# A change to a kernel

A Trainium2 kernel in Tile. Each change is traced through the code before it is run; then its result is given, and at the end why.

## The inputs

The reference program's inputs, by name, type and shape:

~~~text
x: float32 [1, 4096, 512]
ctx_1024: float32 [1, 3202, 512]
itok_BxS2_4_31999: int32 [1, 3202]
ctxb_2048x64: float32 [1, 3202, 64]
L0_xattn_A: float32 [64, 64]
L0_xattn_Bmat: float32 [512, 64]
L0_xattn_Cmat: float32 [64, 512]
L0_xattn_W_in: float32 [512, 512]
L0_xattn_b_in: float32 [512]
L0_xattn_W_qkv: float32 [1536, 512]
L0_xattn_b_qkv: float32 [1536]
L0_xattn_W_o: float32 [512, 512]
L0_xattn_b_o: float32 [512]
L0_xattn_W_prog: float32 [512, 64]
L0_xattn_b_prog: float32 [512]
L0_xattn_g1: float32 [512]
L0_xattn_beta1: float32 [512]
L0_xattn_g2: float32 [512]
L0_xattn_beta2: float32 [512]
~~~

## The kernel

This version passes the check below. Parts that the changes do not touch are left out, as marked.

~~~python
from contextlib import ExitStack
import concourse.bass as bass
import concourse.tile as tile
from concourse import mybir
from concourse.masks import make_identity
from concourse._compat import with_exitstack
F32 = mybir.dt.float32
BF16 = mybir.dt.bfloat16
I32 = mybir.dt.int32
AF = mybir.ActivationFunctionType
ALU = mybir.AluOpType
AX = mybir.AxisListType
PSUM = bass.MemoryType.PSUM
DRAM = bass.MemoryType.DRAM
T, S2, H, NH, HD, NS = 4096, 3202, 512, 8, 64, 64
P = 128
NC = H // P
NCH = 26
CK = 124
NDC = NCH // 2
GC = 4
QB = 512
NQB = T // QB
NT = QB // P
QU = QB // 2
LAG = 3
EPS = 1e-5
L = 16
WARM = 8
NCK = T // L // 2
TOL = 2.0**-21
def keys(c):
    return CK if c < GC else CK - 1
def key0(c):
    return c * (CK - 1) + min(c, GC)
@with_exitstack
def xattn_ssm_kernel(
    ctx: ExitStack,
    tc: tile.TileContext,
    x: bass.AP,
    ctx_in: bass.AP,
    ctxb: bass.AP,
    at: bass.AP,
    bmat: bass.AP,
    cmat: bass.AP,
    w_in: bass.AP,
    b_in: bass.AP,
    wqkv_t: bass.AP,
    b_qkv: bass.AP,
    wo_t: bass.AP,
    b_o: bass.AP,
    wprog_t: bass.AP,
    b_prog: bass.AP,
    g1: bass.AP,
    beta1: bass.AP,
    g2: bass.AP,
    beta2: bass.AP,
    out: bass.AP,
):
    nc = tc.nc
    dram = ctx.enter_context(tc.tile_pool(name="dram", bufs=1, space=DRAM))
    x1d = dram.tile([T, H], F32, name="x1d")
    kd = dram.tile([NC, NDC, P, 2 * CK], F32, name="kd")
    vd = dram.tile([NC, NDC, CK, 2, P], F32, name="vd")
    const = ctx.enter_context(tc.tile_pool(name="const", bufs=1))
    u = const.tile([P, L, NCK], F32, name="u")
    ident = const.tile([P, P], F32, name="ident")
    make_identity(nc, ident)
    ones = const.tile([P, HD], F32, name="ones")
    nc.vector.memset(ones, 1.0)
    neg_half = const.tile([P, 1], F32, name="neg_half")
    nc.gpsimd.memset(neg_half, -0.5)
    g1s = const.tile([P, NC], F32, name="g1s")
    be1s = const.tile([P, NC], F32, name="be1s")
# ... lines 75 to 82 stand in the diff
    modb = const.tile([P, H], F32, name="modb")
    a_t = const.tile([P, P], F32, name="a_t")
    nc.vector.memset(a_t, 0.0)
    actx = ctx.enter_context(ExitStack())
    kv = actx.enter_context(tc.tile_pool(name="kv", bufs=1))
# ... lines 88 to 108 stand in the diff
            return xh
        return scaled if later else scaled()
    def transposes(pool, tag, xh, n, name):
        tp = pool.tile([P, NC, P], F32, tag=tag, name=f"tp_{name}")
        for c in range(NC):
            nc.tensor.transpose(
# ... lines 115 to 296 stand in the diff
            xn = xnp.tile([P, NC, QU], F32, tag="xn", name=f"xn_{Q}_{half}")
            xns.append(xn)
            for t in range(NT // 2):
                r = Q * QB + half * QU + t * P
                xt = xp_.tile([P, H], F32, tag="x", name=f"x_{r}", bufs=3)
                nc.sync.dma_start(xt, x[r : r + P, :])
                yield False
                scaled = normalize(xt, P, f"x{r}", later=True)
                yield False
                yield False
                xh = scaled()
                yield False
                tp = transposes(ps_m, "m", xh, P, f"x{r}")
                yield True
                nc.scalar.copy(xn[:, :, t * P : (t + 1) * P], tp)
                yield False
                yield False
        for hp in range(NC):
            pq = ps_m.tile([P, 512], F32, tag="m", name=f"pq_{Q}_{hp}")
            for half in range(2):
                for i in range(NC):
                    nc.tensor.matmul(
                        pq[:, half * QU : (half + 1) * QU],
                        wq[:, i, hp * P : (hp + 1) * P],
                        xns[half][:, i, :],
                        start=(i == 0),
                        stop=(i == NC - 1),
                    )
            yield True
            t = qp.tile([P, QB], F32, tag="q", name=f"q_{Q}_{hp}")
            nc.scalar.activation(
                t, pq, AF.Identity, bias=bias[:, hp : hp + 1], scale=HD**-0.5
# ... lines 329 to 334 stand in the diff
        for b in range(2):
            for a in range(2):
                r = slice(a * HD, (a + 1) * HD)
                nc.tensor.matmul(
                    s[:n, a, b, :],
                    kts[(*w["at"][:2], c)][r, b * n : (b + 1) * n],
                    q[r],
                    start=True,
                    stop=True,
                )
        t = sp_.tile([CK, 2, 2, QU], F32, tag="s", name=f"p_{w['name']}_{c}")
        w["s"][c] = t
        w["ps"] = s
        nc.scalar.copy(t[:n], s[:n])
    def running(w, c):
        n, s = keys(2 * c), w["ps"]
        if c == 0:
            w["top"] = w["s"][0]
            return
        before = w["top"]
        if c == 1:
            w["top"] = accp.tile([CK, 2, 2, QU], F32, tag="top", name=f"top_{w['name']}")
        nc.vector.tensor_tensor(w["top"][:n], s[:n], before[:n], ALU.max)
    def maximum(w):
        m = small.tile([P, 2, 2], F32, tag="m", name=f"m_{w['name']}")
        tps = []
        for t in range(2):
            tp = ps_m.tile([P, 2, 2, CK], F32, tag="m", name=f"tt_{w['name']}_{t}")
            tps.append(tp)
            for a in range(2):
                for b in range(2):
                    nc.tensor.transpose(
                        tp[:, a, b, :],
                        w["top"][:, a, b, t * P : (t + 1) * P],
                        ident[:CK, :CK],
                    )
        yield
        for t in range(2):
            nc.vector.tensor_reduce(
                m[:, t, :], tps[t].rearrange("p a b k -> p a (b k)"), AX.X, ALU.max
            )
        yield
        mb = ps_b.tile([P, 2, QU], F32, tag="b", name=f"mb_{w['name']}")
        w["mb"] = mb
        for t in range(2):
            for a in range(2):
                nc.tensor.transpose(
                    mb[:CK, a, t * P : (t + 1) * P],
                    m[:, t, a : a + 1].to_broadcast([P, CK]),
                    ident,
                )
    def subtract(w, c):
        n, t = keys(2 * c), w["s"][c]
        nc.vector.tensor_tensor(
            t[:n],
            t[:n],
            w["mb"][:n].unsqueeze(2).to_broadcast([n, 2, 2, QU]),
            ALU.subtract,
        )
    def weights(w, c):
        n, t = keys(2 * c), w["s"][c]
        nc.scalar.activation(t[:n], t[:n], AF.Exp)
        if w["last"] and c in PE_SUMS:
            return
        before = w.get("acc")
        if before is None:
            w["acc"] = t
            return
        if c == 1:
            w["acc"] = accp.tile([CK, 2, 2, QU], F32, tag="acc", name=f"acc_{w['name']}")
        nc.gpsimd.tensor_tensor(w["acc"][:n], t[:n], before[:n], ALU.add)
    def product(w, c):
        n, t = keys(2 * c), w["s"].pop(c)
        if c == 0:
            w["po"] = ps_o.tile([P, 2, QU], F32, tag="o", name=f"po_{w['name']}")
        for b in range(2):
            for a in range(2):
                nc.tensor.matmul(
                    w["po"][a * HD : (a + 1) * HD, 0, :],
                    vts[(*w["at"][:2], c)][:n, b, a * HD : (a + 1) * HD],
                    t[:n, a, b, :],
                    start=(c == 0 and b == 0),
                    stop=(c == NDC - 1 and b == 1),
                )
        if w["last"] and c in PE_SUMS:
            if c == PE_SUMS[0]:
                w["pd"] = ps_m.tile([P, 512], F32, tag="m", name=f"pd_{w['name']}")
            sums(w["pd"], t, n, c == PE_SUMS[0], False)
    def sums(pd, t, n, start, stop):
        for b in range(2):
            for a in range(2):
                nc.tensor.matmul(
                    pd[a * HD : (a + 1) * HD, :QU],
                    ones[:n],
# ... lines 429 to 432 left out
    def finish_last(w):
        Q, hp, half = w["at"]
        o = o_t[Q, hp][:, half * QU : (half + 1) * QU]
        nc.scalar.copy(o, w["po"][:, 0, :])
        sums(w["pd"], w["acc"], CK, False, True)
        rd = op.tile([P, QU], F32, tag="rd", name="rd_last", bufs=1)
# ... lines 439 to 442 left out
        nc.vector.tensor_tensor(o, o, rd, ALU.mult)
    def finish(w):
        Q, hp, half = w["at"]
        name = w["name"]
        if half == 0:
            o_t[Q, hp] = op.tile([P, QB], F32, tag="o", name=f"o_{Q}_{hp}")
        o = o_t[Q, hp][:, half * QU : (half + 1) * QU]
        nc.scalar.copy(o, w["po"][:, 0, :])
        acc = w["acc"]
        both = accp.tile([CK, 2, QU], F32, tag="both", name=f"both_{name}", bufs=1)
        nc.gpsimd.tensor_tensor(both, acc[:, :, 0, :], acc[:, :, 1, :], ALU.add)
        yield False
        yield False
        pd = ps_m.tile([P, 2, 2, CK], F32, tag="m", name=f"pd_{name}")
        for t in range(2):
            for a in range(2):
                nc.tensor.transpose(
                    pd[:, t, a, :], both[:, a, t * P : (t + 1) * P], ident[:CK, :CK]
                )
        yield True
        rd = small.tile([P, 2, 2], F32, tag="rd", name=f"rd_{name}")
        nc.vector.tensor_reduce(rd, pd, AX.X, ALU.add)
        nc.vector.reciprocal(rd, rd)
        wide = op.tile([P, 2, 2, HD], F32, tag="rd", name=f"wide_{name}", bufs=1)
        nc.scalar.copy(wide, rd.unsqueeze(3).to_broadcast([P, 2, 2, HD]))
        yield False
        yield False
        rb = ps_m.tile([P, 512], F32, tag="m", name=f"rb_{name}")
        for t in range(2):
            nc.tensor.transpose(
                rb[:, t * P : (t + 1) * P],
                wide[:, t].rearrange("p a d -> p (a d)"),
                ident,
            )
        yield True
        nc.vector.tensor_tensor(o, o, rb[:, :QU], ALU.mult)
        yield False
    def project(Q, tiles=range(NT), pools=None):
        xp, n_x, n_t = pools or (xp_, 3, 1)
        for t in tiles:
            r = Q * QB + t * P
            xt = xp.tile([P, H], F32, tag="x", name=f"xr_{r}", bufs=n_x)
            nc.sync.dma_start(xt, x[r : r + P, :])
            yield False
            nc.gpsimd.tensor_tensor(xt, xt, rowb, ALU.add)
            pa = ps_m.tile([P, H], F32, tag="m", name=f"pa_{r}")
            for c in range(NC):
                nc.tensor.matmul(
                    pa,
                    o_t[Q, c][:, t * P : (t + 1) * P],
                    wo[:, c, :],
                    start=(c == 0),
                    stop=(c == NC - 1),
                )
            yield True
            x1 = xp.tile([P, H], F32, tag="x1", name=f"x1_{r}")
            nc.vector.tensor_tensor(x1, pa, xt, ALU.add)
            scaled = normalize(x1, P, f"y{r}", later=True)
            xs = x1
            if Q == NQB - 1:
                nc.gpsimd.tensor_tensor(xt, x1, modb, ALU.add)
                xs = xt
            yield False
            yield False
            yield False
            xh = scaled()
            yield False
            nc.sync.dma_start(x1d[r : r + P, :], xs)
            tp = transposes(ps_m, "m", xh, P, f"y{r}")
            yield True
            xn = xp.tile([P, NC, P], F32, tag="xn2", name=f"xn2_{r}", bufs=n_t)
            nc.scalar.copy(xn, tp)
            yield False
            yield False
            half, c0 = divmod(r // L, NCK)
            hs = slice(half * NS, (half + 1) * NS)
            pu = ps_m.tile([P, P], F32, tag="m", name=f"pu_{r}")
            for c in range(NC):
                nc.tensor.matmul(
                    pu[hs], wc[:, c, :], xn[:, c, :], start=(c == 0), stop=(c == NC - 1)
                )
            yield True
            nc.vector.tensor_scalar(
                u[hs, :, c0 : c0 + P // L].rearrange("s j c -> s c j"),
                pu[hs].rearrange("s (c j) -> s c j", j=L),
                bu[hs],
                None,
                ALU.add,
            )
            yield False
    kts, vts = {}, {}
    def load_k(i, c):
        Q, hp, half = units[i]
        if half == 0:
            t = kp.tile([P, 2 * CK], F32, tag="k", name=f"k_{Q}_{hp}_{c}")
            n = 2 * keys(2 * c)
            nc.sync.dma_start(t[:, :n], kd[hp, c, :, :n])
            kts[Q, hp, c] = t
    def load_v(i, c):
        Q, hp, half = units[i]
        if half == 0:
            t = kp.tile([CK, 2, P], F32, tag="v", name=f"v_{Q}_{hp}_{c}")
            n = keys(2 * c)
            nc.sync.dma_start(t[:n], vd[hp, c, :n])
            vts[Q, hp, c] = t
    units = [(Q, hp, half) for Q in range(NQB) for hp in range(NC) for half in range(2)]
    steps = [(i, c) for i in range(len(units)) for c in range(NDC)]
    AHEAD = 4
    PE_SUMS = range(2, NDC, 2)
    ws, first, rest = {}, [], []
    held = {}
    def at(k):
        if 0 <= k < len(steps):
            return ws[steps[k][0]], steps[k][1]
    def background(more=True):
        for k, g in enumerate((first, rest)):
            for again in range(2):
                if not g or not (more or held.get(k)):
                    break
                was = held.get(k)
                held[k] = next(g[0], None)
                if held[k] is None:
                    g.pop(0)
# ... lines 566 to 573 stand in the diff
        for g in range(len(steps) + NDC + LAG + 2):
            b = g - NDC - LAG
            if g + AHEAD < len(steps):
                load_k(*steps[g + AHEAD])
            if 0 <= b + AHEAD < len(steps):
                load_v(*steps[b + AHEAD])
            if g < len(steps):
                i, c = steps[g]
                Q, hp, half = units[i]
                if c == 0:
                    ws[i] = dict(
                        name=f"{Q}_{hp}_{half}", at=units[i], s={}, last=i == len(units) - 1,
                        q=qt[Q, hp][:, half * QU : (half + 1) * QU],
                    )
                    if (hp, half) == (1, 1) and Q + 1 < NQB:
                        rest.append(queries(Q + 1))
            now, prev, sub, exp, mul = at(g), at(g - 1), at(b), at(b - 1), at(b - 2)
            ends = {k: at(g - k)[0] for k in (1, 2, 3) if at(g - k) and at(g - k)[1] == NDC - 1}
            if 3 in ends and sub:
                subtract(*sub)
            if prev:
                running(*prev)
            if exp:
                weights(*exp)
            if now:
                scores(*now)
            if 3 not in ends and sub:
                subtract(*sub)
            if 2 in ends:
                next(ends[2]["max"])
            if mul:
                product(*mul)
                if mul[0]["last"] and mul[1] == NDC - 1:
                    finish_last(mul[0])
                elif mul[1] == NDC - 1:
                    first.append(finish(mul[0]))
                    if mul[0]["at"][1:] == (NC - 1, 1):
                        rest.insert(0, project(mul[0]["at"][0]))
            if 3 in ends:
                next(ends[3]["max"], None)
            background(more=1 not in ends)
            if 1 in ends:
                ends[1]["max"] = maximum(ends[1])
                next(ends[1]["max"])
        while first or rest:
            background()
    lctx.close()
    tp_ = ctx.enter_context(tc.tile_pool(name="tp_", bufs=1))
    x1r = x1d.rearrange("(v c j) o -> v j c o", v=2, j=L)
    outr = out.rearrange("(v c j) o -> v j c o", v=2, j=L)
    done = (NQB - 1) * QB // L - NCK
    rows = {}
    def fetch(v, j, c0, c1, name):
        if (v, j) not in rows or c0 == 0:
            rows[v, j] = tp_.tile([P, H], F32, tag="row", name=f"row_{name}_{v}_{j}", bufs=2 * L)
        t = rows[v, j][c0:c1]
        nc.sync.dma_start(t, x1r[v, j, c0:c1])
        if c0 == 0:
            nc.gpsimd.tensor_tensor(t, t, modb[:c1], ALU.add)
    tails = [project(NQB - 1, (t,), (tp_, NT, NT)) for t in range(NT)]
    for g in tails:
        next(g)
    for j in range(L):
        fetch(0, j, 0, NCK, "c")
        fetch(1, j, 0, done, "c")
    while tails:
        for g in list(tails):
            if next(g, None) is None:
                tails.remove(g)
    for j in range(L):
        fetch(1, j, done, NCK, "c")
    sp = tp_
    c2 = sp.tile([P, H], F32, name="c2")
    for k in (0, NS):
        nc.scalar.dma_start(c2[k : k + NS], cmat)
    a_half = sp.tile([P, P], F32, name="a_half")
    nc.vector.tensor_scalar(a_half, a_t, 0.5, None, ALU.mult)
    thp = ctx.enter_context(tc.tile_pool(name="thp", bufs=2))
    ps_z = ctx.enter_context(tc.tile_pool(name="ps_z", bufs=3, space=PSUM))
    ps_y = ctx.enter_context(tc.tile_pool(name="ps_y", bufs=3, space=PSUM))
# ... lines 654 to 656 left out
    nc.vector.tensor_copy(us[NS:, 0:1], u[:NS, L - 1, NCK - 1 :])
# ... lines 658 to 660 left out
    def move(dst, t):
        nc.vector.tensor_copy(dst[:, 1:], t[:, : NCK - 1])
        nc.vector.tensor_copy(dst[NS:, 0:1], t[:NS, NCK - 1 :])
    def sweep(first, start, name, each=None):
        banks = {}
        for j in range(first, L):
            q = j // 4
            if q not in banks:
                z = ps_z.tile([P, 4, NCK], F32, tag="z", name=f"z_{name}_{q}")
                if q:
                    nc.tensor.matmul(
                        z, a_t, u[:, 4 * q - 1 : 4 * q + 3, :], start=True, stop=True
                    )
                else:
                    nc.tensor.matmul(z[:, 0, :], a_t, us, start=True, stop=True)
                    nc.tensor.matmul(
                        z[:, 1:, :], a_t, u[:, :3, :], start=False, stop=True,
# ... lines 678 to 681 left out
            before = h[:, j - 1, :] if j > first else start
# ... lines 683 to 686 left out
            th = thp.tile([P, NCK], F32, tag="th", name=f"th_{name}_{j}")
            nc.scalar.activation(th, zj, AF.Tanh, scale=0.5)
            nc.vector.scalar_tensor_tensor(h[:, j, :], th, 1.0, zj, ALU.add, ALU.mult)
            if each is not None:
                each(j)
    def output(j, name):
        s = thp.tile([P, NCK], F32, tag="st", name=f"st_{name}_{j}")
        nc.vector.scalar_tensor_tensor(s, h[:, j, :], 0.5, u[:, j, :], ALU.mult, ALU.add)
        pys = []
        for v in range(2):
            r = slice(v * NS, (v + 1) * NS)
            py = ps_y.tile([P, H], F32, tag="y", name=f"py_{name}_{j}_{v}")
            pys.append(py)
            nc.tensor.matmul(py, s[r], c2[r], start=True, stop=True)
        for v, py in enumerate(pys):
            y = rows[v, j]
            nc.vector.tensor_tensor(y, py, y, ALU.add)
# ... lines 704 to 712 left out
    nc.vector.tensor_reduce(
        top, h[:, L - 1, :], AX.X, ALU.max, apply_absolute_value=True
    )
    nc.vector.tensor_scalar(top, top, TOL, None, ALU.mult)
# ... lines 717 to 720 left out
    nc.vector.tensor_scalar(df, df, -1.0, None, ALU.mult)
    nc.vector.tensor_scalar(df, df, top, None, ALU.is_le)
    nc.vector.tensor_tensor(ok, ok, df, ALU.mult)
    bad = sp.tile([P, 1], F32, name="bad")
    nc.vector.tensor_reduce(bad, ok, AX.X, ALU.add, negate=True)
    nc.vector.tensor_scalar(bad, bad, float(NCK), None, ALU.add)
    pbad = ps_y.tile([P, H], F32, tag="y", name="pbad")
    nc.tensor.matmul(pbad[0:1, 0:1], bad, ones[:, 0:1], start=True, stop=True)
# ... lines 729 to 743 left out
_INS = [
# ... lines 745 to 751 left out
    (_L + "b_in", _columns),
    (_L + "W_qkv", lambda a: a.T),
    (_L + "b_qkv", _columns),
    (_L + "W_o", lambda a: a.T),
    (_L + "b_o", None),
    (_L + "W_prog", lambda a: a.T),
    (_L + "b_prog", lambda a: a.reshape(1, -1)),
    (_L + "g1", _columns),
    (_L + "beta1", _columns),
    (_L + "g2", _columns),
    (_L + "beta2", _columns),
]
def kernel(**inputs):
# ... lines 765 to 767 left out
    from concourse import mybir as _mybir
    from concourse.bass_utils import run_bass_kernel_spmd as _run
    nc = _bacc.Bacc("TRN2", target_bir_lowering=False, num_devices=1)
    arrays, args = {}, []
    for name, lay in _INS:
# ... lines 773 to 775 left out
        args.append(
            nc.dram_tensor(
                f"in_{name}_dram", a.shape, _mybir.dt.from_np(a.dtype), kind="ExternalInput"
            ).ap()
        )
    args.append(nc.dram_tensor("out_dram", (T, H), F32, kind="ExternalOutput").ap())
# ... lines 782 to 784 left out
    return r.results[0]["out_dram"].reshape(1, T, H)
~~~

## The check

Each version is built for the chip and then run in the instruction-level simulator with its race detector on. The run must end, and the outputs must be finite and agree with the reference within bounds. A version can fail by a data race, a semaphore race, a deadlock, NaN or inf, wrong values, a read of memory that it has not written, or a refusal by the build. The simulator fills memory that was never written with NaN and refuses most reads of bytes that still belong to an earlier tile. Tile gives a tile its slot at its first write; tiles of one tag take their slots in the order in which the code first writes them, while other ready work may be reordered; a deadlock over slots is found when the kernel is built.

## Change 1, to the kernel above

~~~diff
--- before.py
+++ after.py
@@ -75,8 +75,6 @@
     g2s = const.tile([P, NC], F32, name="g2s")
     be2s = const.tile([P, NC], F32, name="be2s")
     bqkv = const.tile([P, 3 * NC], F32, name="bqkv")
-    for t, src in ((g1s, g1), (be1s, beta1), (g2s, g2), (be2s, beta2), (bqkv, b_qkv)):
-        nc.sync.dma_start(t, src)
     wc = const.tile([P, NC, NS], F32, name="wc")
     bu = const.tile([P, 1], F32, name="bu")
     rowb = const.tile([P, H], F32, name="rowb")
@@ -88,21 +86,22 @@
     wq = kv.tile([P, NC, H], F32, name="wq")
     wo = kv.tile([P, NC, H], F32, name="wo")
     ln = actx.enter_context(tc.tile_pool(name="ln", bufs=2))
-    def normalize(xt, n, name, later=False):
-        st = ln.tile([P, nc.vector.BN_STATS_DIM], F32, tag="st", name=f"st_{name}")
+    def normalize(xt, n, name, later=False, pool=None):
+        pool = pool or ln
+        st = pool.tile([P, nc.vector.BN_STATS_DIM], F32, tag="st", name=f"st_{name}")
         nc.vector.bn_stats(st[:n], xt[:n])
-        mv = ln.tile([P, nc.vector.BN_AGGR_DIM], F32, tag="mv", name=f"mv_{name}")
+        mv = pool.tile([P, nc.vector.BN_AGGR_DIM], F32, tag="mv", name=f"mv_{name}")
         nc.vector.bn_aggr(mv[:n], st[:n])
-        ve = ln.tile([P, 1], F32, tag="ve", name=f"ve_{name}")
+        ve = pool.tile([P, 1], F32, tag="ve", name=f"ve_{name}")
         nc.gpsimd.tensor_scalar(ve[:n], mv[:n, 1:2], EPS, None, ALU.add)
-        rstd = ln.tile([P, 1], F32, tag="rstd", name=f"rstd_{name}")
+        rstd = pool.tile([P, 1], F32, tag="rstd", name=f"rstd_{name}")
         nc.gpsimd.tensor_tensor(rstd[:n], ve[:n], neg_half[:n], ALU.pow)
-        nmr = ln.tile([P, 1], F32, tag="nmr", name=f"nmr_{name}")
+        nmr = pool.tile([P, 1], F32, tag="nmr", name=f"nmr_{name}")
         nc.gpsimd.tensor_scalar(
             nmr[:n], mv[:n, 0:1], rstd[:n], -1.0, ALU.mult, ALU.mult
         )
         def scaled():
-            xh = ln.tile([P, H], F32, tag="xh", name=f"xh_{name}")
+            xh = pool.tile([P, H], F32, tag="xh", name=f"xh_{name}")
             nc.scalar.activation(
                 xh[:n], xt[:n], AF.Identity, bias=nmr[:n], scale=rstd[:n]
             )
@@ -115,182 +114,11 @@
                 tp[:, c, :n], xh[:n, c * P : (c + 1) * P], ident[:n, :n]
             )
         return tp[:, :, :n]
-    prep = ExitStack()
-    kps = prep.enter_context(tc.tile_pool(name="kps", bufs=2, space=PSUM))
-    wp = prep.enter_context(tc.tile_pool(name="wkv", bufs=1))
-    cin = prep.enter_context(tc.tile_pool(name="cin", bufs=3))
-    ctp = prep.enter_context(tc.tile_pool(name="cT", bufs=2))
-    wk = wp.tile([P, NC, H], F32, name="wk")
-    wv = wp.tile([P, NC, H], F32, name="wv")
-    wsrc = wqkv_t.rearrange("(c p) o -> p c o", p=P)
-    nc.scalar.dma_start(wk, wsrc[:, :, H : 2 * H])
-    nc.scalar.dma_start(wv, wsrc[:, :, 2 * H : 3 * H])
-    nc.scalar.dma_start(wq, wsrc[:, :, 0:H])
-    nc.scalar.dma_start(wo, wo_t.rearrange("(c p) o -> p c o", p=P))
-    bias = const.tile([P, 3 * NC], F32, name="bias")
-    for k, w in ((1, wk), (2, wv), (0, wq)):
-        pb = kps.tile([P, 512], F32, tag="t", name=f"pb_{k}")
-        for o in range(NC):
-            for i in range(NC):
-                nc.tensor.matmul(
-                    pb[:, o : o + 1],
-                    w[:, i, o * P : (o + 1) * P],
-                    be1s[:, i : i + 1],
-                    start=(i == 0),
-                    stop=(i == NC - 1),
-                )
-        nc.vector.tensor_tensor(
-            bias[:, k * NC : (k + 1) * NC],
-            pb[:, :NC],
-            bqkv[:, k * NC : (k + 1) * NC],
-            ALU.add,
-        )
-        for i in range(NC):
-            nc.vector.tensor_scalar(
-                w[:, i, :], w[:, i, :], g1s[:, i : i + 1], None, ALU.mult
-            )
-    nc.vector.tensor_scalar(bias[:, :NC], bias[:, :NC], HD**-0.5, None, ALU.mult)
-    for g in range(0, NCH, GC):
-        chunks = range(g, min(g + GC, NCH))
-        k0 = key0(g)
-        n_g = sum(keys(c) for c in chunks)
-        ct = ctp.tile([P, NC, GC * CK], F32, tag="ct", name=f"ct_{g}")
-        for c in chunks:
-            n, o = keys(c), key0(c) - k0
-            xt = cin.tile([CK, H], F32, tag="cx", name=f"cx_{c}")
-            nc.sync.dma_start(xt[:n], ctx_in[key0(c) : key0(c) + n, :])
-            xh = normalize(xt, n, f"c{c}")
-            copy = nc.vector.tensor_copy if c % 2 else nc.scalar.copy
-            copy(ct[:, :, o : o + n], transposes(kps, "t", xh, n, f"c{c}"))
-            pv = kps.tile([P, 512], F32, tag="v", name=f"pv_{c}")
-            for i in range(NC):
-                nc.tensor.matmul(
-                    pv[:n, :H],
-                    ct[:, i, o : o + n],
-                    wv[:, i, :],
-                    start=(i == 0),
-                    stop=(i == NC - 1),
-                )
-            vs = cin.tile([CK, NC, P], F32, tag="vs", name=f"vs_{c}")
-            nc.scalar.copy(vs[:n], pv[:n, :H])
-            nc.sync.dma_start(
-                vd[:, c // 2, :n, c % 2, :].rearrange("h p d -> p h d"), vs[:n]
-            )
-        for hp in range(NC):
-            pk = kps.tile([P, 512], F32, tag="k", name=f"pk_{g}_{hp}", bufs=3)
-            for i in range(NC):
-                nc.tensor.matmul(
-                    pk[:, :n_g],
-                    wk[:, i, hp * P : (hp + 1) * P],
-                    ct[:, i, :n_g],
-                    start=(i == 0),
-                    stop=(i == NC - 1),
-                )
-            ks = cin.tile([P, GC * CK], F32, tag="ks", name=f"ks_{g}_{hp}")
-            nc.scalar.activation(
-                ks[:, :n_g], pk[:, :n_g], AF.Identity, bias=bias[:, NC + hp : NC + hp + 1]
-            )
-            for c in chunks[::2]:
-                n, o = 2 * keys(c), key0(c) - k0
-                nc.sync.dma_start(kd[hp, c // 2, :, :n], ks[:, o : o + n])
-    prep.close()
-    ps_m = actx.enter_context(tc.tile_pool(name="ps_m", bufs=2, space=PSUM))
-    lctx = ExitStack()
-    ps_s = lctx.enter_context(tc.tile_pool(name="ps_s", bufs=2, space=PSUM))
-    ps_b = lctx.enter_context(tc.tile_pool(name="ps_b", bufs=1, space=PSUM))
-    ps_o = lctx.enter_context(tc.tile_pool(name="ps_o", bufs=1, space=PSUM))
-    with tc.tile_pool(name="prep", bufs=1) as pp:
-        for k in (0, NS):
-            nc.scalar.dma_start(a_t[k : k + NS, k : k + NS], at)
-        win = pp.tile([P, NC, H], F32, name="win")
-        nc.scalar.dma_start(win, w_in.rearrange("(c p) i -> p c i", p=P))
-        bm = pp.tile([P, NC, NS], F32, name="bm")
-        nc.scalar.dma_start(bm, bmat.rearrange("(c p) s -> p c s", p=P))
-        bi = pp.tile([P, NC], F32, name="bi")
-        nc.scalar.dma_start(bi, b_in)
-        pb = ps_o.tile([P, 512], F32, tag="o", name="pb")
-        for c in range(NC):
-            nc.tensor.matmul(
-                pb[:NS, 0:1], bm[:, c, :], bi[:, c : c + 1], start=(c == 0), stop=False
-            )
-        for i in range(NC):
-            pw = ps_m.tile([P, 512], F32, tag="m", name=f"pw_{i}")
-            for c in range(NC):
-                nc.tensor.matmul(
-                    pw[:, :NS],
-                    win[:, c, i * P : (i + 1) * P],
-                    bm[:, c, :],
-                    start=(c == 0),
-                    stop=(c == NC - 1),
-                )
-            nc.vector.tensor_copy(wc[:, i, :], pw[:, :NS])
-        for i in range(NC):
-            nc.tensor.matmul(
-                pb[:NS, 0:1], wc[:, i, :], be2s[:, i : i + 1], start=False, stop=(i == NC - 1)
-            )
-        for k in (0, NS):
-            nc.vector.tensor_copy(bu[k : k + NS], pb[:NS, 0:1])
-        for i in range(NC):
-            nc.vector.tensor_scalar(
-                wc[:, i, :], wc[:, i, :], g2s[:, i : i + 1], None, ALU.mult
-            )
-        cb = pp.tile([CK, NCH, NS], F32, name="cb")
-        a = GC * CK
-        nc.scalar.dma_start(
-            cb[:, :GC, :], ctxb[:a, :].rearrange("(c p) d -> p c d", p=CK)
-        )
-        nc.scalar.dma_start(
-            cb[: CK - 1, GC:, :], ctxb[a:, :].rearrange("(c p) d -> p c d", p=CK - 1)
-        )
-        wp_t = pp.tile([NS, H], F32, name="wp_t")
-        nc.scalar.dma_start(wp_t, wprog_t)
-        bp = pp.tile([1, 2, H], F32, name="bp")
-        nc.scalar.dma_start(bp[:, 0, :], b_prog)
-        nc.scalar.dma_start(bp[:, 1, :], b_o.rearrange("(a h) -> a h", a=1))
-        pm = ps_m.tile([P, 512], F32, tag="m", name="pm")
-        for c in range(NCH):
-            n = keys(c)
-            nc.tensor.matmul(
-                pm[:NS, 0:1],
-                cb[:n, c, :],
-                ones[:n, 0:1],
-                start=(c == 0),
-                stop=(c == NCH - 1),
-            )
-        mean = pp.tile([NS, 1], F32, name="mean")
-        nc.vector.tensor_scalar(mean, pm[:NS, 0:1], 1.0 / S2, None, ALU.mult)
-        ones_row = pp.tile([1, P], F32, name="ones_row")
-        nc.vector.memset(ones_row, 1.0)
-        def rows(dst, k, name, terms):
-            pr = ps_m.tile([P, 512], F32, tag="m", name=f"pr_{name}")
-            for i, (left, right) in enumerate(terms):
-                nc.tensor.matmul(
-                    pr[0:1, :], left, right, start=(i == 0), stop=(i == len(terms) - 1)
-                )
-            row = pp.tile([1, H], F32, name=f"row_{name}")
-            nc.vector.tensor_tensor(row, pr[0:1, :], bp[:, k, :], ALU.add)
-            pmod = ps_m.tile([P, 512], F32, tag="m", name=f"pmod_{name}")
-            nc.tensor.matmul(pmod, ones_row, row, start=True, stop=True)
-            nc.vector.tensor_copy(dst, pmod)
-        rows(modb, 0, "mod", [(mean, wp_t)])
-        rows(
-            rowb,
-            1,
-            "o",
-            [
-                (bias[:, 2 * NC + c : 2 * NC + c + 1], wo[:, c, :])
-                for c in range(NC)
-            ],
-        )
     xp_ = actx.enter_context(tc.tile_pool(name="xp", bufs=2))
     xnp = actx.enter_context(tc.tile_pool(name="xnp", bufs=2))
     qp = actx.enter_context(tc.tile_pool(name="qp", bufs=6))
-    accp = actx.enter_context(tc.tile_pool(name="accp", bufs=2))
-    op = actx.enter_context(tc.tile_pool(name="op", bufs=6))
-    small = actx.enter_context(tc.tile_pool(name="small", bufs=2))
-    kp = lctx.enter_context(tc.tile_pool(name="kp", bufs=NDC))
-    sp_ = lctx.enter_context(tc.tile_pool(name="sp_", bufs=NDC + LAG + 4))
-    qt, o_t = {}, {}
+    ps_m = actx.enter_context(tc.tile_pool(name="ps_m", bufs=2, space=PSUM))
+    qt = {}
     def queries(Q):
         xns = []
         for half in range(2):
@@ -329,6 +157,243 @@
             )
             qt[Q, hp] = t
             yield False
+    prep = ExitStack()
+    kps = prep.enter_context(tc.tile_pool(name="kps", bufs=2, space=PSUM))
+    wp = prep.enter_context(tc.tile_pool(name="wkv", bufs=1))
+    cin = prep.enter_context(tc.tile_pool(name="cin", bufs=3))
+    ctp = prep.enter_context(tc.tile_pool(name="cT", bufs=2))
+    wsrc = wqkv_t.rearrange("(c p) o -> p c o", p=P)
+    bias = const.tile([P, 3 * NC], F32, name="bias")
+    wk = wp.tile([P, NC, H], F32, name="wk")
+    wv = wp.tile([P, NC, H], F32, name="wv")
+    raw = [wp.tile([P, NC, H], F32, name=f"raw_{k}") for k in "qkv"]
+    def fetch_w(k):
+        nc.scalar.dma_start(raw[k], wsrc[:, :, k * H : (k + 1) * H])
+    def gain(k, w):
+        for i in range(NC):
+            nc.vector.tensor_scalar(
+                w[:, i, :], raw[k][:, i, :], g1s[:, i : i + 1], None, ALU.mult
+            )
+    def shift(k):
+        pr = ps_m.tile([P, 512], F32, tag="m", name=f"pr_{k}")
+        for i in range(NC):
+            nc.tensor.matmul(
+                pr[0:1, :], be1s[:, i : i + 1], raw[k][:, i, :],
+                start=(i == 0), stop=(i == NC - 1),
+            )
+        yield
+        row = wp.tile([1, H], F32, name=f"shift_{k}")
+        nc.vector.tensor_copy(row, pr[0:1, :])
+        yield
+        pb = ps_m.tile([P, 512], F32, tag="m", name=f"pb_{k}")
+        for o in range(NC):
+            nc.tensor.matmul(
+                pb[:, o : o + 1], row[:, o * P : (o + 1) * P], ones[0:1, 0:1],
+                start=True, stop=True,
+            )
+        yield
+        nc.vector.tensor_tensor(
+            bias[:, k * NC : (k + 1) * NC],
+            pb[:, :NC],
+            bqkv[:, k * NC : (k + 1) * NC],
+            ALU.add,
+        )
+        yield
+    def side():
+        fetch_w(0)
+        yield from shift(2)
+        nc.scalar.dma_start(wo, wo_t.rearrange("(c p) o -> p c o", p=P))
+        yield
+        gain(0, wq)
+        yield from shift(0)
+        nc.vector.tensor_scalar(bias[:, :NC], bias[:, :NC], HD**-0.5, None, ALU.mult)
+        win = wp.tile([P, NC, H], F32, name="win")
+        nc.scalar.dma_start(win, w_in.rearrange("(c p) i -> p c i", p=P))
+        bm = wp.tile([P, NC, NS], F32, name="bm")
+        nc.scalar.dma_start(bm, bmat.rearrange("(c p) s -> p c s", p=P))
+        bi = wp.tile([P, NC], F32, name="bi")
+        nc.scalar.dma_start(bi, b_in)
+        cb = wp.tile([CK, NCH, NS], F32, name="cb")
+        a = GC * CK
+        nc.scalar.dma_start(
+            cb[:, :GC, :], ctxb[:a, :].rearrange("(c p) d -> p c d", p=CK)
+        )
+        nc.scalar.dma_start(
+            cb[: CK - 1, GC:, :], ctxb[a:, :].rearrange("(c p) d -> p c d", p=CK - 1)
+        )
+        for _ in range(6):
+            yield
+        nc.scalar.dma_start(rowb, b_o.rearrange("(a h) -> a h", a=1).to_broadcast([P, H]))
+        nc.scalar.dma_start(modb, b_prog.to_broadcast([P, H]))
+        wp_t = wp.tile([NS, H], F32, name="wp_t")
+        nc.scalar.dma_start(wp_t, wprog_t)
+        for k in (0, NS):
+            nc.scalar.dma_start(a_t[k : k + NS, k : k + NS], at)
+        pw = ps_m.tile([P, 512], F32, tag="m", name="pw")
+        for c in range(NC):
+            nc.tensor.matmul(
+                pw[:NS, :], bm[:, c, :], win[:, c, :], start=(c == 0), stop=(c == NC - 1)
+            )
+        yield
+        wct = wp.tile([NS, H], F32, name="wct")
+        nc.vector.tensor_copy(wct, pw[:NS, :])
+        yield
+        pt = ps_m.tile([P, NC, P], F32, tag="m", name="pt")
+        for i in range(NC):
+            nc.tensor.transpose(
+                pt[:, i, :NS], wct[:, i * P : (i + 1) * P], ident[:NS, :NS]
+            )
+        yield
+        wcr = wp.tile([P, NC, NS], F32, name="wcr")
+        nc.vector.tensor_copy(wcr, pt[:, :, :NS])
+        for i in range(NC):
+            nc.vector.tensor_scalar(
+                wc[:, i, :], wcr[:, i, :], g2s[:, i : i + 1], None, ALU.mult
+            )
+        yield
+        pb = ps_m.tile([P, 512], F32, tag="m", name="pb")
+        for c in range(NC):
+            nc.tensor.matmul(
+                pb[:NS, 0:1], bm[:, c, :], bi[:, c : c + 1], start=(c == 0), stop=False
+            )
+        for i in range(NC):
+            nc.tensor.matmul(
+                pb[:NS, 0:1], wcr[:, i, :], be2s[:, i : i + 1], start=False, stop=(i == NC - 1)
+            )
+        yield
+        for k in (0, NS):
+            nc.vector.tensor_copy(bu[k : k + NS], pb[:NS, 0:1])
+        sums = wp.tile([CK, 2, NS], F32, name="sums")
+        nc.vector.tensor_reduce(
+            sums[:, 0, :], cb[:, :GC, :].rearrange("p c d -> p d c"), AX.X, ALU.add
+        )
+        nc.vector.tensor_reduce(
+            sums[: CK - 1, 1, :],
+            cb[: CK - 1, GC:, :].rearrange("p c d -> p d c"),
+            AX.X,
+            ALU.add,
+        )
+        yield
+        pm = ps_m.tile([P, 512], F32, tag="m", name="pm")
+        for i, n in enumerate((CK, CK - 1)):
+            nc.tensor.matmul(
+                pm[:NS, 0:1], sums[:n, i, :], ones[:n, 0:1], start=(i == 0), stop=(i == 1)
+            )
+        yield
+        mean = wp.tile([NS, 1], F32, name="mean")
+        nc.vector.tensor_scalar(mean, pm[:NS, 0:1], 1.0 / S2, None, ALU.mult)
+        yield
+        for dst, terms in (
+            (modb, [(mean, wp_t)]),
+            (rowb, [(bias[:, 2 * NC + c : 2 * NC + c + 1], wo[:, c, :]) for c in range(NC)]),
+        ):
+            pr = ps_m.tile([P, 512], F32, tag="m", name="pr")
+            for i, (left, right) in enumerate(terms):
+                nc.tensor.matmul(
+                    pr, left.to_broadcast([left.shape[0], P]), right,
+                    start=(i == 0), stop=(i == len(terms) - 1),
+                )
+            yield
+            nc.vector.tensor_tensor(dst, pr, dst, ALU.add)
+            yield
+        yield from queries(0)
+    cxs, xhs, cts = {}, {}, {}
+    def load_chunk(c):
+        if c < NCH:
+            n = keys(c)
+            xt = cin.tile([CK, H], F32, tag="cx", name=f"cx_{c}", bufs=5)
+            nc.sync.dma_start(xt[:n], ctx_in[key0(c) : key0(c) + n, :])
+            cxs[c] = xt
+    def norm_chunk(c):
+        if c < NCH:
+            xhs[c] = normalize(cxs.pop(c), keys(c), f"c{c}", pool=cin)
+    def turn_chunk(c):
+        if c < NCH:
+            g, n = c // GC, keys(c)
+            if c % GC == 0:
+                cts[g] = ctp.tile([P, NC, GC * CK], F32, tag="ct", name=f"ct_{g}")
+            o = key0(c) - key0(g * GC)
+            copy = nc.vector.tensor_copy if c % 2 else nc.scalar.copy
+            copy(cts[g][:, :, o : o + n], transposes(kps, "t", xhs.pop(c), n, f"c{c}"))
+    with tc.manual_schedule():
+        load_chunk(0)
+        nc.scalar.dma_start(g1s, g1)
+        fetch_w(2)
+        load_chunk(1)
+        for t, src in ((be1s, beta1), (bqkv, b_qkv), (g2s, g2), (be2s, beta2)):
+            nc.sync.dma_start(t, src)
+        load_chunk(2)
+        fetch_w(1)
+        load_chunk(3)
+        norm_chunk(0)
+        norm_chunk(1)
+        turn_chunk(0)
+        gain(2, wv)
+        turn_chunk(1)
+        norm_chunk(2)
+        work = side()
+        first = shift(1)
+        for c in range(NCH):
+            load_chunk(c + 4)
+            norm_chunk(c + 3)
+            g, n = c // GC, keys(c)
+            ct, o = cts[g], key0(c) - key0(g * GC)
+            pv = kps.tile([P, 512], F32, tag="v", name=f"pv_{c}")
+            for i in range(NC):
+                nc.tensor.matmul(
+                    pv[:n, :H],
+                    ct[:, i, o : o + n],
+                    wv[:, i, :],
+                    start=(i == 0),
+                    stop=(i == NC - 1),
+                )
+            turn_chunk(c + 2)
+            vs = cin.tile([CK, NC, P], F32, tag="vs", name=f"vs_{c}")
+            nc.scalar.copy(vs[:n], pv[:n, :H])
+            nc.sync.dma_start(
+                vd[:, c // 2, :n, c % 2, :].rearrange("h p d -> p h d"), vs[:n]
+            )
+            if c < GC:
+                if c == 0:
+                    gain(1, wk)
+                next(first)
+            else:
+                next(work, None)
+            if c % GC < GC - 1 and c < NCH - 1:
+                continue
+            n_g = o + n
+            for hp in range(NC):
+                pk = kps.tile([P, 512], F32, tag="k", name=f"pk_{g}_{hp}")
+                for i in range(NC):
+                    nc.tensor.matmul(
+                        pk[:, :n_g],
+                        wk[:, i, hp * P : (hp + 1) * P],
+                        ct[:, i, :n_g],
+                        start=(i == 0),
+                        stop=(i == NC - 1),
+                    )
+                ks = cin.tile([P, GC * CK], F32, tag="ks", name=f"ks_{g}_{hp}")
+                nc.scalar.activation(
+                    ks[:, :n_g], pk[:, :n_g], AF.Identity, bias=bias[:, NC + hp : NC + hp + 1]
+                )
+                for b in range(g * GC, c + 1, 2):
+                    m, k = 2 * keys(b), key0(b) - key0(g * GC)
+                    nc.sync.dma_start(kd[hp, b // 2, :, :m], ks[:, k : k + m])
+                for _ in range(2 if g > 2 else 1):
+                    next(work, None)
+        left = sum(1 for _ in work)
+        assert left < 12, left
+    prep.close()
+    lctx = ExitStack()
+    ps_s = lctx.enter_context(tc.tile_pool(name="ps_s", bufs=2, space=PSUM))
+    ps_b = lctx.enter_context(tc.tile_pool(name="ps_b", bufs=1, space=PSUM))
+    ps_o = lctx.enter_context(tc.tile_pool(name="ps_o", bufs=1, space=PSUM))
+    accp = actx.enter_context(tc.tile_pool(name="accp", bufs=2))
+    op = actx.enter_context(tc.tile_pool(name="op", bufs=6))
+    small = actx.enter_context(tc.tile_pool(name="small", bufs=2))
+    kp = lctx.enter_context(tc.tile_pool(name="kp", bufs=NDC))
+    sp_ = lctx.enter_context(tc.tile_pool(name="sp_", bufs=NDC + LAG + 4))
+    o_t = {}
     def scores(w, c):
         n, q = keys(2 * c), w["q"]
         s = ps_s.tile([P, 2, 2, QU], F32, tag="s", name=f"s_{w['name']}_{c}")
@@ -566,8 +631,6 @@
                     continue
                 if not was:
                     break
-    for _ in queries(0):
-        pass
     with tc.manual_schedule():
         for g in range(AHEAD):
             load_k(*steps[g])
~~~

### Trace

1. Hunks in order.
 - Hunk 1 drops the sync loads of `g1s, be1s, g2s, be2s, bqkv`.
 - Hunk 2 gives `normalize` a `pool` argument, default `ln`.
 - Hunk 3 removes the old preparation and moves `ps_m` (tag "m", 2 slots) ahead of it.
 - Hunk 4 adds the new preparation: pools `kps`, `wp`, `cin`, `ctp`; tiles `raw_q/k/v`, `wk`, `wv`; generators `shift` and `side`; chunk helpers; and a `tc.manual_schedule()` loop. The main pools follow it.
 - Hunk 5 drops the drain of `queries(0)`, now run by `side`.

2. Removed loads. `nc.scalar.dma_start(g1s, g1)` and the four-pair loop in the scheduled block refill all five tiles. The first reader of `g1s` is `gain(2, wv)`, after its load. The first reader of `be1s` and `bqkv` is `shift(1)`, stepped at c=0. `wq` used to come by DMA and now comes from `gain(0, wq)` out of `raw[0]`, after `fetch_w(0)`. `wk` comes from `gain(1, wk)` at c=0 and is first read at c=3. Every name has a writer.

3. Is PSUM within 8 banks? In preparation `ps_m` has 2 and `kps` has tags t, v, k at 2 slots of one 2 KiB bank: 6. That totals 8, which is why "k" lost `bufs=3`. After `prep.close()` `ps_s` takes 2 tiles of 1024 fp32 (4 banks), `ps_b` 1, `ps_o` 1, `ps_m` 2: again 8.

4. SBUF in preparation, per partition. `wp`: `wk`, `wv`, three `raw`, `win` at 8 KiB make 48; `cb` 6.5; `shift` rows 6; `wp_t`, `wct` 4; `bm`, `wcr`, `sums` about 2.5; in all about 67 KiB. `cin`: cx 10, vs 6, ks 6, xh 6, about 28. `ctp`: 15.5. The outer pools (const 15, kv 16, ln 4, xp at most 12, xnp 8, qp 12) are about 67. The sum is near 178 KiB against about 208. The main-phase pools are the same set as before.

5. Slots in `cin` and `ctp`. A deadlock over these slots needs tile n+bufs to be written no later than the last reader of tile n in code.
 - cx, 5 slots: `cx_5` is loaded at c=1 and `cx_0` was consumed by `norm_chunk(0)` before the loop. In the middle `cx_{n+5}` loads at c=n+1, while `cx_n` is normalized at c=n-3.
 - xh, 3 slots: `xh_3` is written at c=0, after `turn_chunk(0)`. In general `xh_{n+3}` comes at c=n and the reader of `xh_n` at c=n-2.
 - ct, 2 slots: `ct_g` is first written at c=4g-2 and `ct_{g-2}` is last read at c=4g-5. For g=2 that is 6 against 3.
 - vs, ks, pv, pk and the transposes are each read by the following copy or DMA.
 All waits point backward in code.

6. Are the chunks of a group turned before use? Chunks 0 and 1 are turned before the loop, and chunk c+2 at trip c. At c=3 `ct[:, i, :n_g]` needs chunks 0 to 3, the last turned at c=1; `n_g` = 372+124 = 496. At c=25, g=6: o=123, n=123, `n_g`=246, with chunks 24 and 25 turned at c=22 and 23. `range(g * GC, c + 1, 2)` gives 24 only, writing `kd[hp, 12]` with m=246. For g=0 it gives 0 and 2 with m=248. All 13 pairs are written.

7. `bias` for keys. `next(first)` runs at c=0,1,2,3 and `shift` has four yields, so no StopIteration arises. The add into `bias[:, 4:8]` runs at c=3, before the `pk` loop reads it. The arithmetic: `pr[0:1]` is beta1 times the unscaled weight; `pb[:, o]` turns 128 row elements into a column through `ones[0:1, 0:1]`. Each column has `start=True`. The Trainium skill's PSUM page says this clears bits over the bank and not data, and no column accumulates later, so earlier columns keep their values.

8. Does `side` finish, and does `assert left < 12` hold? Calls of `next(work, None)`: c=3 gives 4; c=4..25 gives 22; g=1 and g=2 give 4 each; g=3..6 give 8 each, 32. Total 66. Yields: `shift(2)` 4, wo 1, `shift(0)` 4, the waiting loop 6, then pw, wct, pt, wcr, pb, sums, pm, mean 8, the two row sums 4: 27. `queries(0)`: four tiles of 7 are 28, and four `hp` of 2 are 8: 36. Total 63. So `work` ends on call 64 and `left` is 0.

9. Tag "m" order. pr_1, pb_1, pr_2, pb_2, pr_0, pb_0, pw, pt, pb, pm, pr, pr, then the query tiles. Each is read one step later, before the next is written, and `shift(1)` is finished before `side` starts at c=3. Two slots suffice.

10. Does a closure meet a rebound name? `side` reads `at`, and a later `def at(k)` rebinds it. `side` is exhausted before that line executes, so `a_t` gets the input. `sums` and `left` inside `side` are locals. `o_t = {}` is set before its users run.

11. The weight product. `pw[:NS]` = bm^T win is [64, 512], the transpose of the old result. Four transposes with `ident[:NS, :NS]` fill `pt[:, i, :NS]`, and exactly these are copied to `wcr`. `bu` uses unscaled `wcr`, as the old order did, and `wc` takes g2. The four transposes share a bank but nothing accumulates there.

12. The context mean. `cb[:, :4]` has 124 partitions and `cb[:123, 4:]` has 22 chunks: 496 + 2706 = 3202 = S2. The second reduce and the matmul stop at 123 partitions, so the unwritten row 123 of `cb[:, 4:]` and of `sums[:, 1]` is never read.

13. `modb` and `rowb`. Both are first loaded by broadcast DMA from DRAM, where a source may repeat, and then get `pr` added. `left.to_broadcast([.., P])` is a free-dim broadcast of the stationary operand, the form `m[:, t, a : a + 1].to_broadcast` takes in the transposes. K is 64 for `mean` with `wp_t`, and 128 for bias with `wo`. The add has one PSUM input, which VectorE permits. `bias[:, 8:12]` was written by `shift(2)` and `wo` loaded after it, both earlier.

14. Are the three `raw` tiles distinct in a one-slot pool? They carry names `raw_q`, `raw_k`, `raw_v` and no tag. If the tag came from the variable `raw`, `fetch_w(1)` would wait on `raw[2]`, which `shift(2)` reads later, and the build would find a cycle. An explicit name is the only thing a comprehension offers as a variable name, so separate slots are the likely reading; this remains the least settled point. The two tiles named "pr" carry tag "m", and the slot follows the tag.

15. Hand-over. `queries(0)` reads `wq` after its gain and `bias[:, :4]` after its scaling, and `qt[0, hp]` is filled before the main loop takes `qt[Q, hp]`. `kd` and `vd` are DRAM tiles whose accesses Tile orders.

16. Weighing. No shape, slot, bank or ordering fault was met. The riskiest new access is the one-slot `raw` set, closed by `name=f"raw_{k}"`; next is the assertion, closed by 66 calls against 63 yields. The forecast is a pass, with a slot deadlock as the main remaining doubt.

Verdict before the run: it passes the check (chance of passing: 85 in 100).

### Result

The version passed the check. It also gave the right result on a Trainium2 chip.

## Why change 1 passed

A near version deadlocked:

~~~text
DeadlockException: Deadlock detected!
Tile wv_118 (needed by I-170, InstTensorScalarPtr from kernel.py::174) is waiting for a slot of tag 'wv' (without tag= or offset=, a tile's tag is its name) of pool 'wkv' (bufs=1); all of that tag's slots are held by wv_121.
If the tiles on a line above must be live at the same time, raise bufs= for their tag or give some of them another tag.
  line 845, in kernel: with _tile.TileContext(nc) as tc:
~~~

From that version to this one:

~~~diff
--- before.py
+++ after.py
@@ -167,5 +167,5 @@
     wk = wp.tile([P, NC, H], F32, name="wk")
     wv = wp.tile([P, NC, H], F32, name="wv")
-    raw = [wp.tile([P, NC, H], F32, name=f"w{k}") for k in "qkv"]
+    raw = [wp.tile([P, NC, H], F32, name=f"raw_{k}") for k in "qkv"]
     def fetch_w(k):
         nc.scalar.dma_start(raw[k], wsrc[:, :, k * H : (k + 1) * H])
~~~

The riskiest place is the one-slot pool `wkv`, where the change holds scaled weights (`wk`, `wv`) and unscaled ones (`raw`) side by side. `gain(2, wv)` writes `wv` while reading `raw[2]`, and `shift(2)` reads `raw[2]` again later, so both must be live together. What keeps them apart is `name=f"raw_{k}"`: the names become `raw_q`, `raw_k`, `raw_v`, none equal to `wk` or `wv`.

The near version used `name=f"w{k}"`, which gives `wq`, `wk`, `wv`; two of these repeat names already in the pool. The message states the rule: "without tag= or offset=, a tile's tag is its name". So `raw[2]` and `wv` shared tag `wv` with `bufs=1`. `raw[2]`, filled by `fetch_w(2)`, is the likely holder `wv_121`; the waiting tile `wv_118` is needed by an `InstTensorScalarPtr`, which fits the `tensor_scalar` in `gain`. The slot could be freed only after readers that include that same instruction. `wk` would have met the same at `gain(1, wk)` (not run).

The other count that had to hold is `assert left < 12`: 66 calls of `next(work, None)` against 63 yields leave 0.

The trace in hindsight. Step 14 decided it: it picked the `raw` tiles in the one-slot pool and closed on the explicit name. It guessed the tag rule there; the message now confirms that the tag is the name, and the open doubt over slots is settled. It did not note that names must also differ from `wk` and `wv`.

Step 9 holds: every tile of tag "m" in the preparation, `tp` and `pq` in `queries(0)` included, is read in the step after its write and before the next one is written. Step 8's 66 and 63 recount correctly.

To carry over. When a change adds untagged tiles to a pool with `bufs=1`, write out each generated name and compare it with the names already in that pool, since the name is the tag and two live tiles of one name cannot both have the slot.
